# A change to a kernel

A Trainium2 kernel in Tile. Each change is traced through the code before it is run; then its result is given, and at the end why.

## The inputs

From the reference program:

~~~python
kernel_name = 'mk_cond_seq_d1_seqx_r2_beb6f3'
def setup_inputs(seed: int=0):
    np.random.seed(seed)
    _w = jnp.asarray
    def _rec_inputs():
        import jax
        import jax.numpy as jnp
        _rk = jax.random.key(seed)
        x = 1.648e-05 + 1 * jax.random.normal(jax.random.fold_in(_rk, 1), (2, 2048, 576), jnp.float32)
        _lenS = 2048 - jax.random.randint(jax.random.fold_in(_rk, 7), (2,), 0, max(1, 2048 // 4) + 1, jnp.int32)
        _lenS2 = 2048 - jax.random.randint(jax.random.fold_in(_rk, 8), (2,), 0, max(1, 2048 // 4) + 1, jnp.int32)
        cond_1152 = 0.00914911 + 1.00357 * jax.random.normal(jax.random.fold_in(_rk, 11), (2, 576), jnp.float32)
        return (x, cond_1152)
    x, cond_1152 = _rec_inputs()
    def _L0_cond_setup():
        import jax, jax.numpy as jnp
        import numpy as np
        HID = 576
        HEADS = 16
        HD = HID // HEADS
        MLP = int(HID * 4.0)
        def _ln(x, eps, gamma=None, beta=None):
            mu = jnp.mean(x, axis=-1, keepdims=True)
            var = jnp.mean(jnp.square(x - mu), axis=-1, keepdims=True)
            y = (x - mu) / jnp.sqrt(var + eps)
            if gamma is not None:
                y = y * gamma + beta
            return y
        key = jax.random.key(seed)
        ks = jax.random.split(key, 12)
        B, N, C = (8, 512, HID)
        s = lambda k, *sh: jax.random.normal(k, sh, dtype=jnp.float32) * 0.02
        return {'x': jax.random.normal(ks[0], (B, N, C), dtype=jnp.float32), 'c': jax.random.normal(ks[1], (B, C), dtype=jnp.float32), 'w_qkv': s(ks[2], C, 3 * C), 'b_qkv': jnp.zeros((3 * C,), jnp.float32), 'w_proj': s(ks[3], C, C), 'b_proj': jnp.zeros((C,), jnp.float32), 'qn_g': jnp.ones((HD,), jnp.float32), 'qn_b': jnp.zeros((HD,), jnp.float32), 'kn_g': jnp.ones((HD,), jnp.float32), 'kn_b': jnp.zeros((HD,), jnp.float32), 'w1': s(ks[4], C, MLP), 'b1': jnp.zeros((MLP,), jnp.float32), 'w2': s(ks[5], MLP, C), 'b2': jnp.zeros((C,), jnp.float32), 'w_ada': s(ks[6], C, 6 * C), 'b_ada': jnp.zeros((6 * C,), jnp.float32)}
    _L0_cond_all = _L0_cond_setup()
    _L0_cond_in = {k: v for k, v in _L0_cond_all.items() if k in ('w_qkv', 'b_qkv', 'w_proj', 'b_proj', 'qn_g', 'qn_b', 'kn_g', 'kn_b', 'w1', 'b1', 'w2', 'b2', 'w_ada', 'b_ada')}
    del _L0_cond_all
    return {'x': x, 'cond_1152': cond_1152, 'L0_cond_w_qkv': _L0_cond_in['w_qkv'], 'L0_cond_b_qkv': _L0_cond_in['b_qkv'], 'L0_cond_w_proj': _L0_cond_in['w_proj'], 'L0_cond_b_proj': _L0_cond_in['b_proj'], 'L0_cond_qn_g': _L0_cond_in['qn_g'], 'L0_cond_qn_b': _L0_cond_in['qn_b'], 'L0_cond_kn_g': _L0_cond_in['kn_g'], 'L0_cond_kn_b': _L0_cond_in['kn_b'], 'L0_cond_w1': _L0_cond_in['w1'], 'L0_cond_b1': _L0_cond_in['b1'], 'L0_cond_w2': _L0_cond_in['w2'], 'L0_cond_b2': _L0_cond_in['b2'], 'L0_cond_w_ada': _L0_cond_in['w_ada'], 'L0_cond_b_ada': _L0_cond_in['b_ada']}
~~~

## The kernel

This version passes the check below. Parts that the changes do not touch are left out, as marked.

~~~python
from contextlib import ExitStack, contextmanager
import concourse.bass as bass
import concourse.tile as tile
from concourse import mybir
from concourse.masks import make_identity
from concourse._compat import with_exitstack
F32 = mybir.dt.float32
F32R = mybir.dt.float32r
I32 = mybir.dt.int32
AF = mybir.ActivationFunctionType
ALU = mybir.AluOpType
AX = mybir.AxisListType
PSUM = bass.MemoryType.PSUM
P = 128
BOUND = 32.0
FULL = 4
NKC = FULL + 1
DIMS = 32
# ... lines 19 to 40 left out
):
    nc = tc.nc
    B, N, C = x.shape
    MLP = w1.shape[1]
    HD = qn_g.shape[0]
    H = C // HD
    NT = N // P
    NPAIR = H // 2
    HALF = C // 2
    BLK = 512
    NBLK = N // BLK
    TPB = BLK // P
# ... lines 53 to 56 left out
    const = ctx.enter_context(tc.tile_pool(name="const", bufs=1))
    dram = ctx.enter_context(tc.tile_pool(name="dram", bufs=1, space=bass.MemoryType.DRAM))
# ... lines 59 to 72 left out
    def opened(name, bufs=1, side="left"):
# ... lines 74 to 91 left out
    def halves(ap):
        return ap.rearrange("p (a f) -> p a f", a=2)
# ... lines 94 to 97 left out
    eps5 = const.tile([P, 1], F32, name="eps5")
# ... lines 99 to 102 left out
    with tc.tile_pool(name="bound", bufs=1, side="right") as bound:
# ... lines 104 to 114 left out
        product = bound.tile([1, 1], F32, name="product")
# ... lines 116 to 138 left out
        ps = bank()[:, :PART]
# ... lines 140 to 165 left out
        ps = ada_rows(was)
        rows = pool.tile([P, 384], F32, name="rows", bufs=1)
# ... lines 168 to 180 left out
        bb = pool.tile([P, 384], F32, name="rows", bufs=1)[:, :PART]
# ... lines 182 to 191 left out
        ps = ada_rows(was)
# ... lines 193 to 203 left out
        st = pool.tile([P, 2, 6], F32, name="st", bufs=2)
        for a in range(2):
            nc.vector.bn_stats(st[:, a, :], xt[:, a * HALF : (a + 1) * HALF])
        mv = pool.tile([P, 2], F32, name="mv", bufs=2)
# ... lines 208 to 210 left out
        rstd = pool.tile([P, 1], F32, name="rstd", bufs=2)
        nc.vector.reciprocal(rstd, std)
        return mv[:, 0:1], rstd
    def rows_normed(pool, xt, repeated=True):
        mean, rstd = rows_measured(pool, xt)
# ... lines 216 to 234 left out
        turned = s_tile()
# ... lines 236 to 258 left out
        st = pool.tile([P, 2, 6], F32, name="st")
        for a in range(2):
            nc.vector.bn_stats(st[:, a, :], xt[:, a * HALF : (a + 1) * HALF])
        mv = pool.tile([P, 2], F32, name="mv")
# ... lines 263 to 265 left out
        rstd = pool.tile([P, 1], F32, name="rstd")
# ... lines 267 to 271 left out
    def transposed(src, tail, apart=False):
        ps = s_tile()
# ... lines 274 to 278 left out
    def modulated(dst, src, which, b, apart=False):
# ... lines 280 to 295 left out
        return dict(bias=mod[:, which, k, b : b + 1], scale=mod[:, which + 1, k, b : b + 1])
    def last_modulated(dst, cols, t1, which, b):
        _, parts, tail = dst
# ... lines 299 to 326 left out
        for part in parts:
            part(outs, stationary, moving, part is parts[0])
    def attention_inputs(b, qk, vt, vv):
        with tc.tile_pool(name=f"a1_{b}", bufs=1) as a1, tc.tile_pool(name=f"a2_{b}", bufs=3) as a2:
# ... lines 331 to 338 left out
                xt = a2.tile([P, C], F32, name="xt")
# ... lines 340 to 365 left out
                sums = a2.tile([P, 2, H], F32, name="sums")
# ... lines 367 to 371 left out
                sq = a2.tile([P, 2, H, HD], F32, name="sq", bufs=2)
                nc.scalar.activation(sq.rearrange("p w h d -> p w (h d)"), qk[:, :, t, :], AF.Square)
                var = a2.tile([P, 2, H], F32, name="var")
                nc.vector.tensor_reduce(var, sq, AX.X, ALU.add)
                nc.scalar.activation(var, var, AF.Sqrt, bias=eps5, scale=1.0 / HD)
                inv = a2.tile([P, 2, H], F32, name="inv")
# ... lines 378 to 387 left out
    def attention(b, qk, vt):
        with tc.tile_pool(name=f"b1_{b}", bufs=1) as b1p, tc.tile_pool(name=f"b2_{b}", bufs=2) as b2p:
# ... lines 390 to 397 left out
            def by_feature(n, p, blk, dst, g):
                st = stage[n, blk % 2]
                src = qk[:, 1 if n == "k" else 0, blk * TPB : (blk + 1) * TPB, p * 2 * HD : (p + 1) * 2 * HD]
                nc.gpsimd.tensor_copy(
                    st[:, :, :, 0:HD], src.rearrange("p t (h d) -> p t h d", d=HD)
                )
                tp = s_tile()[:, 0, :]
                for i in range(TPB):
                    nc.tensor.transpose(
                        tp[:, i * P : (i + 1) * P], st[:, i].rearrange("p h e -> p (h e)"), ident
                    )
                nc.vector.tensor_scalar(dst, tp, gains[g], biases[g], ALU.mult, ALU.add)
# ... lines 410 to 413 left out
                        kts[p] = b2p.tile([P, N], F32, name="kt", bufs=3)
                    by_feature("k", p, i, kts[p][:, i * BLK : (i + 1) * BLK], "k")
                else:
                    qt = b2p.tile([P, BLK], F32, name="qt", bufs=5)
# ... lines 418 to 440 left out
                qt = b2p.tile([P, BLK], F32, name="qs")
# ... lines 442 to 470 left out
                inv = b2p.tile([P, TPB, 2], F32, name="inv")
# ... lines 472 to 506 left out
    def projection(b, qk):
        with tc.tile_pool(name=f"c1_{b}", bufs=1) as c1, tc.tile_pool(name=f"c2_{b}", bufs=3) as c2:
            wp = c1.tile([P, NKC, C], F32, name="wp")
            load_rows(wp, w_proj)
            g1, gb1 = gate_rows(c1, 0, b), gate_rows(c1, 1, b)
            def by_feature(t):
                ott = c2.tile([P, NKC, P], F32, name="ott")
                tail = c2.tile([P, 2, 64], F32, name="tail")
                nc.gpsimd.tensor_copy(
                    tail, qk[:, 0, t, 512:576].unsqueeze(1).to_broadcast([P, 2, 64])
                )
                t4, t1 = transposed(qk[:, 0, t, 0:512], tail.rearrange("p a e -> p (a e)"))
                nc.scalar.copy(ott[:, 0:4, :].rearrange("p k n -> p (k n)"), t4)
                nc.scalar.copy(ott[:, 4, :], t1[:, :P])
                return ott
            ott = by_feature(0)
            for t in range(NT):
                xt = c2.tile([P, C], F32, name="xt")
# ... lines 525 to 614 left out
    def head_rows(first, count=HD):
        at = first
# ... lines 617 to 620 left out
    def block_of_small():
        xs = {}
# ... lines 623 to 628 left out
        held, spare = {}, []
# ... lines 630 to 632 left out
            held["spare"] = outs.tile([P, 11, C], F32, name="spare")
# ... lines 634 to 648 left out
        def not_sooner(there):
            nc.vector.tensor_copy(met, there[0:1, 0:1])
# ... lines 651 to 671 left out
        def rows_chosen(work):
            at = {i: work.tile([P, P], F32, name=f"sel{i}") for i in range(2)}
# ... lines 674 to 692 left out
        def scaled(dst, part, rows, w, of_ends=0):
            gain, bias = (gb_at[rows, of_ends, i, w : w + 1] for i in range(2))
            nc.vector.tensor_scalar(dst, part, gain, bias, ALU.mult, ALU.add)
        def parted(ends, rows, w):
            low, sign = ((low_q, sign_q), (low_k, sign_k))[w]
            n = min(ends.shape[1], BLK)
            for c0 in range(0, ends.shape[1], n):
                part, up, value = ends[rows, c0 : c0 + n], high[rows, :n], ended[rows, :n]
# ... lines 701 to 705 left out
        def take_k(p):
# ... lines 707 to 710 left out
            src = lambda c: slice(c * N // 2, (c + 1) * N // 2)
# ... lines 712 to 718 left out
        def take_k_block(t0, t1):
            c, k0 = divmod(t0 * P, N // 2)
            dst, rows = slice(k0, k0 + (t1 - t0) * P), slice(64 * c, 64 * c + 64)
            rows_taken(nc.sync, km[0], ke[0], (c,), C, lambda c: slice(t0 * P, t1 * P), dst)
            def made():
                scaled(km[0][rows, dst], km[0][rows, dst], rows, 1)
                parted(ke[0][:, dst], rows, 1)
            return made
        def take_q(p, qb):
            i, full = qb % 2, slice(0, P)
            src = lambda c: slice(qb * BLK, (qb + 1) * BLK)
            rows_taken(nc.sync, qm[i], qe[i], range(2), p * 2 * HD, src, slice(0, BLK))
            return [lambda: scaled(qm[i], qm[i], full, 0), lambda: parted(qe[i], full, 0)]
        def last_chunk(dst, w, groups, f):
            src = w[512:576, :].rearrange("p (g a f) -> p g a f", g=groups, a=2)
            for a in range(2):
                nc.sync.dma_start(out=dst[64 * a : 64 * a + 64, :, :], in_=src[:, :, a, :])
        def centred(part):
            heads = part.rearrange("p k (h d) -> p k h d", d=HD)
            sums = xs["pool"].tile([P, FULL, H], F32, name="sums", bufs=1)[: part.shape[0], : part.shape[1], : heads.shape[2]]
# ... lines 739 to 741 left out
        saved = {}
# ... lines 743 to 748 left out
        def first_weights(then):
# ... lines 750 to 767 left out
            def ends_made(w):
                part = slice(w * C, (w + 1) * C)
# ... lines 770 to 772 left out
            sums = pool.tile([P, 4, 2, 3, HALF], F32, name="weight_sums")
            wq4_less = pool.tile([P, 3, HALF], F32R, name="wq4_less")
            raw_less = pool.tile([64, 3, HALF], F32, name="raw_less")
            def block(k, a):
                return wq[:, 2 * k : 2 * k + 2, :].rearrange("p k (w a f) -> p k w a f", w=3, a=2)[:, :, :, a, :]
            def sum_made(i):
                for k in range(2):
                    one, other = (
# ... lines 781 to 786 left out
            def ends_less():
                rows = raw.rearrange("p (w a f) -> p w a f", w=3, a=2)
                nc.vector.tensor_tensor(raw_less, rows[:, :, 1, :], rows[:, :, 0, :], ALU.subtract)
                weight_parts(wq4_less, raw_less)
            def sums_kept():
                saved["sums"] = dram.tile([P, 4, 2, 3, HALF], F32, name="sums_kept")
                saved["less"] = dram.tile([P, 3, HALF], F32, name="less_kept")
# ... lines 794 to 797 left out
            def bias_made():
# ... lines 799 to 802 left out
                saved["bq"] = dram.tile([2 * C], F32, name="bq_kept")
# ... lines 804 to 808 left out
            def kept():
                saved["wq"] = dram.tile([P, FULL, 2 * C], F32, name="wq_kept")
                saved["wq4"] = dram.tile([P, 3 * C], F32, name="wq4_kept")
# ... lines 812 to 825 left out
        def tile_loaded(src, queue):
            xt = xs["tiles"].pop(0)
            xs["tiles"].append(xt)
            queue.dma_start(out=xt[:, :C], in_=src)
            return xt
        def tile_normed(xt):
            return rows_normed(xs["pool"], xt)
        SQ = 32
        def tile_turned(xt, queue):
            rows_normed(xs["pool"], xt, repeated=False)
            return squares_turned(xt, queue)
        def squares_turned(xt, queue, squares=None):
            if squares is None:
                squares = xs["pool"].tile([P, C], F32, name="squares", bufs=xs["squares"])
            nc.vector.transpose(squares, xt[:, :C])
            xs["count"] = xs.get("count", 0) + 1
            turned = dram.tile([C, P], F32, name=f"turned{xs['count']}")
            by_square = turned.rearrange("(k d) (g j) -> g d k j", d=SQ, j=SQ)
            for g in range(P // SQ):
                queue.dma_start(
                    out=by_square[g], in_=squares[g * SQ : (g + 1) * SQ, :].rearrange("p (k j) -> p k j", j=SQ)
                )
            return turned
        def turned_loaded(dst, cols, turned, queue):
            full, parts, _ = dst
            queue.dma_start(out=full[:, :, cols], in_=turned[0:512, :].rearrange("(k p) n -> p k n", p=P))
            for r0 in (0, 64):
                queue.dma_start(out=parts[r0 : r0 + 64, 1, cols].bitcast(F32), in_=turned[512:576, :])
        def turned_modulated(dst, cols, which, b):
            full, parts, _ = dst
            for k in range(FULL):
                part = full[:, k, cols]
                nc.scalar.activation(part, part, AF.Identity, **affine(which, k, b))
            last_modulated(dst, cols, parts[:, 1, cols].bitcast(F32), which, b)
        def input_loaded(turned, queue, pool=None):
            xnt = part_tiles(pool, P, bufs=1) if pool else part_tiles(xs["pool"], P, bufs=3)
            turned_loaded(xnt, slice(0, P), turned, queue)
            return xnt
        def input_modulated(b, xnt):
            turned_modulated(xnt, slice(0, P), 0, b)
            return xnt
        def second_by_feature(rows):
            xnt = part_tiles(xs["pool"], P, bufs=3)
            t4, t1 = transposed(*rows)
            modulated_parts(xnt, slice(0, P), t4, t1[:, :P], 0, 0)
            return xnt
        def first_modulated():
            xnt = part_tiles(xs["pool"], P, bufs=3)
            modulated_parts(xnt, slice(0, P), x_first[:, :512], x_first[:, 512:], 0, 0)
            return xnt
        def inputs(b, weights, making, work, xnts, turned, loaded):
# ... lines 877 to 896 stand in the diff
                nc.vector.reciprocal(inv, var)
                heads = both[t][:, part].rearrange("p (h d) -> p h d", d=HD)
                nc.gpsimd.tensor_tensor(heads, heads, inv.unsqueeze(2).to_broadcast([P, n, HD]), ALU.mult)
            qk_rows["dram"] = dram.tile([2 * C, N], F32, name=f"qk{b}")
            by_square = qk_rows["dram"].rearrange("(k d) (t g j) -> t g d k j", d=SQ, g=P // SQ, j=SQ)
            NSQ = C // SQ
            def by_feature(t, w0=0, w1=2, ready=True, queue=nc.sync):
                begun = [*taken] if ready else []
# ... lines 905 to 911 stand in the diff
                        out=by_square[t, g][:, w0 * NSQ : w1 * NSQ, :],
                        in_=turned_qk[g * SQ : (g + 1) * SQ, part].rearrange("p (k j) -> p k j", j=SQ),
                    )
                for do in begun:
                    do()
                if t == TPB - 1 and w0 == 0:
                    taken.extend(take_q(0, 0))
                if t in key_blocks and w1 == 2:
                    taken.append(take_k_block(*key_blocks[t]))
            def product(w, t, ps=None, steps=(0, 1)):
                ps = ps or s_tile()
                full, parts, _ = xnts[t]
                for a in range(2):
                    f = slice(w * C + a * HALF, w * C + (a + 1) * HALF)
                    out_a = ps[:, a, :HALF]
                    for k in range(FULL) if 0 in steps else ():
                        nc.tensor.matmul(out_a, full[:, k, :], wq[:, k, f], start=k == 0, stop=False)
                    for i in range(2) if 1 in steps else ():
                        nc.tensor.matmul(out_a, parts[:, i, :], wq4[:, f], start=False, stop=i == 1)
                return ps
            def two_steps(w, t):
                ps = product(w, t, None, (0,))
                return product(w, t, ps, (1,))
# ... lines 935 to 943 stand in the diff
                        vv[:, t, :, 0:HD].rearrange("p (a h) d -> p a h d", a=2),
                        ps[:, :, :HALF].rearrange(heads, d=HD),
                        bias.rearrange(heads, d=HD),
                        ALU.add,
                    )
            def begun(t):
                if t + 4 < NT:
                    loaded[t + 4] = tile_loaded(x[b, (t + 4) * P : (t + 5) * P, :], nc.gpsimd)
                if t + 2 < NT and t + 2 not in xnts:
                    xnts[t + 2] = input_loaded(turned.pop(t + 2), nc.gpsimd)
            def turned_ahead(t):
                if t + 3 in loaded:
                    turned[t + 3] = tile_turned(loaded.pop(t + 3), nc.gpsimd)
            def modulated_ahead(t):
                if t + 1 < NT and t + 1 not in modulated:
                    input_modulated(b, xnts[t + 1])
            def bias_rows():
                spread = work.tile([P, 3, 2, HALF], F32R, name="bias_rows")
                ones = work.tile([P, P], F32R, name="ones")
                nc.gpsimd.memset(spread.bitcast(F32), 0.0)
                nc.gpsimd.memset(ones.bitcast(F32), 0.0)
                nc.gpsimd.memset(ones[0:2, :].bitcast(F32), 1.0)
                value, up = ended[0:2, :HALF], high[0:2, :HALF]
                for w in range(3):
                    first, second = (bq[0:2, w * C + a * HALF : w * C + (a + 1) * HALF] for a in range(2))
                    nc.vector.tensor_tensor(value, second, first, ALU.subtract)
                    for a, part in enumerate((first, value)):
                        nc.vector.tensor_scalar(up, part, sign_q[0:2, :], None, ALU.mult)
                        nc.vector.scalar_tensor_tensor(
                            spread[0:2, w, a, :], part, low_q[0:2, :], up.bitcast(F32), ALU.mult, ALU.add
                        )
                return spread, ones
            def seven_products(w, t0, operands):
                sums, less, spread, ones, more = operands
# ... lines 978 to 985 left out
                factors = {
                    1: (a11, by_block(0, 0)),
                    2: (a12, by_block(1, 0)),
                    3: (more[:, 2], by_block(1, 1)),
                    4: (a22, by_sum(3)),
                    5: (more[:, 0], by_sum(0)),
                    6: (more[:, 1], by_sum(1)),
# ... lines 993 to 996 left out
                for group in ((1,), (2, 6), (5, 7), (4, 3)):
                    ps = s_tile()
                    for a, m in enumerate(group):
# ... lines 1000 to 1004 left out
                        if m in (1, 5):
                            nc.tensor.matmul(out[m], ones, spread[:, w, int(m == 5), :], start=False, stop=True)
                        if m in tails:
                            i, w_ = tails[m]
                            for j in range(2):
                                nc.tensor.matmul(out[m], parts[i][:, j, :], w_, start=False, stop=j == 1)
# ... lines 1011 to 1020 stand in the diff
                    two = lambda ap: ap.rearrange("p t (h d) -> p t h d", d=HD)
                single = lambda ap: ap if w < 2 else ap.rearrange("p (h d) -> p h d", d=HD)
                both_t = slice(0, 2)
                spread_over = lambda ap: ap.unsqueeze(1).to_broadcast([P, 2, *ap.shape[1:]])
                tt = nc.vector.tensor_tensor
                return [
                    lambda: tt(dst(both_t, 0), two(out[2, 6]), spread_over(single(one)), ALU.add),
                    lambda: tt(dst(both_t, 1), two(out[5, 7]), spread_over(dst(1, 0)), ALU.add),
# ... lines 1029 to 1035 stand in the diff
                more = work.tile([P, 3, 2, P], F32, name="more", bufs=2)
                tt = nc.gpsimd.tensor_tensor
                tt(more[:, 0], c[:, 0:2, :], c[:, 2:4, :], ALU.add)
                tt(more[:, 1], more[:, 0], a[:, 0:2, :], ALU.subtract)
# ... lines 1040 to 1146 stand in the diff
            if b == 0:
                made, ends_made, bias_made, bias_spread, kept, summed = making
                done, modulated = 3, {0, 1, 2}
                ends_made(2)
                rows = {t: tile_normed(loaded.pop(t)) for t in (1, 2)}
                chosen = rows_chosen(work)
                bias_made()
                v = two_steps(2, 0)
                biased(2, v, 0)
                made(0)
                xnts[1] = second_by_feature(rows[1])
                bias_spread(True)
                v = product(2, 1)
                biased(2, v, 1)
                ends_made(0)
                xnts[2] = second_by_feature(rows[2])
                bias_spread(False)
                v = product(2, 2)
                biased(2, v, 2)
# ... lines 1166 to 1169 left out
                for t in range(done):
                    q = two_steps(0, t) if t == 0 else product(0, t)
# ... lines 1172 to 1229 left out
            taken = key_rows[-2:]
            return taken
        NG = NT // 4
        def attend(b, pool, hooks, key_rows):
# ... lines 1234 to 1265 left out
            def finish(p, qb, ot):
                den = pool.tile([P, BLK], F32, name="den")
                for h in range(2):
                    sums = den_dram[b, p, qb, h, :]
                    nc.sync.dma_start(out=sums.unsqueeze(0), in_=ot[64 * h + HD : 64 * h + HD + 1, :])
                    nc.sync.dma_start(out=den[64 * h : 64 * h + 64, :], in_=sums.partition_broadcast(64))
                def divided():
                    nc.vector.reciprocal(den, den)
                    nc.vector.tensor_tensor(ot, ot, den, ALU.mult)
                    cols = slice(qb * BLK, (qb + 1) * BLK)
                    for h in range(2):
                        for c, row, d, n in head_rows((2 * p + h) * HD):
                            for r in (row,) if c < FULL else (row, row + 64):
                                nc.sync.dma_start(
                                    out=held["qo"][r : r + n, c, cols], in_=ot[64 * h + d : 64 * h + d + n, :]
                                )
# ... lines 1282 to 1284 left out
            for p, qb, g in [*steps, (None, None, None)]:
# ... lines 1286 to 1291 left out
                if g == 1 and qb == 0 and p + 1 < NPAIR:
                    for i, do in enumerate(take_k(p + 1)):
                        later[3 + NG * i].append(do)
                if behind is not None:
# ... lines 1296 to 1302 left out
                    if bg == NG - 1:
                        later[2 if bp == NPAIR - 1 else 3].append(finish(bp, bqb, ot))
                if (p, qb, g) in hooks:
                    due = hooks[p, qb, g]() or []
                    later[1] = due[:1] + later[1]
                    later[2] = due[1:] + later[2]
                later.append([])
                for do in later.pop(0):
                    do()
                behind = (p, qb, g, pts)
            for do in [do for group in later for do in group]:
                do()
        def output_weights(b):
            pool, close = opened("wp", side="right")
            wp = pool.tile([P, FULL, C], F32, name="wp")
            wp4 = pool.tile([P, 1, HALF], F32, name="wp4")
# ... lines 1319 to 1345 stand in the diff
            if t < NT:
                not_sooner(spare[t % 2])
                nc.gpsimd.dma_start(out=spare[t % 2], in_=x[b, t * P : (t + 1) * P, :])
            if t > 0:
                rows = spare[(t - 1) % 2]
                nc.gpsimd.tensor_tensor(rows, rows, spare[2], ALU.add)
                nc.gpsimd.dma_start(out=x1_dram[b, (t - 1) * P : t * P, :], in_=rows)
        def outputs(b, weights, between, scratch, turned_of=lambda t: None):
            wp, wp4, g1, pool = weights
            x1s, to_turn = {}, []
            def residual(t):
                if t < NT:
                    x1s[t] = scratch[t % len(scratch)]
                    nc.gpsimd.dma_start(out=x1s[t], in_=x1_dram[b, t * P : (t + 1) * P, :])
            def evicted(ts):
                for t in ts:
                    product = pool.tile([P, C], F32, name="product", bufs=2)
                    nc.vector.tensor_tensor(halves(product), tiles[t % 4][:, :, :HALF], halves(g1), ALU.mult)
                    products.append((t, product))
            def summed():
                while to_turn:
                    turn, x1, scales = to_turn.pop(0)
                    normed = km[0][:, :C]
                    nc.vector.tensor_scalar(normed, x1, *scales, ALU.subtract, ALU.mult)
                    turn(normed)
                begun = []
                while products:
                    t, product = products.pop(0)
# ... lines 1374 to 1387 left out
            for t0 in range(0, NT, 4):
                tiles, sums = [], []
                for t in range(t0, t0 + 4):
# ... lines 1391 to 1394 left out
                    sums.append((
                        [ps[:, a, :HALF] for a in range(2)],
                        lambda k, a, t=t: held["qo"][:, k, t * P : (t + 1) * P],
                        lambda k, a: wp[:, k, a * HALF : (a + 1) * HALF] if k < FULL else wp4[:, 0, :],
                    ))
                    if t < t0 + 2:
                        whole(*sums[-1], True)
                summed()
                for i, sum_ in enumerate(sums):
# ... lines 1404 to 1407 left out
                whole(*sums[2], False)
                evicted((t0 + 2,))
                placed(t0 + 3)
                whole(*sums[3], False)
# ... lines 1412 to 1414 left out
        xnts, turned, loaded = {0: first_modulated()}, {}, {}
        def row_loaded(t, queue=nc.sync):
            loaded[t] = tile_loaded(x[0, t * P : (t + 1) * P, :], queue)
        weights, close_weights, making = first_weights(row_loaded)
        row_loaded(3, nc.gpsimd)
        for b in range(B):
# ... lines 1421 to 1426 stand in the diff
            close_work()
            close_outs = outs_opened()
            att, close_att = opened("att")
            close_psum()
            close_psum = opened_psum(b=8)
            km[1] = att.tile([P, N // 2], F32, name="km1")
            qm[1] = att.tile([P, BLK], F32, name="qm1")
            opening = {}
            def ada_opened():
                opening["ada"], opening["close"] = opened("ada_later", 2, side="right")
                opening["was"] = ada_weights(opening["ada"], GATES[0])
                opening["gates"] = gate_biases(opening["ada"], GATES[0], GATES[2])
            def ada_gates():
                gates(opening["was"], opening["gates"], *GATES[:2])
                opening["was"] = ada_weights(opening["ada"], LATER[0])
                opening["biases"] = feature_biases(opening["ada"], LATER[0], nc.sync)
            def ada_feature_rows():
                opening["rows"] = feature_rows(opening["ada"], opening["was"], opening["biases"])
            def ada_features():
                features(opening["rows"], LATER[1])
                opening["close"]()
            def output_opened():
                opening["wp"] = output_weights(b)
            hooks = {
                (4, 0, 1): output_opened,
            }
            hooks |= {
# ... lines 1454 to 1477 stand in the diff
                attend(b, att, hooks, left)
            close_att()
            close_psum()
            close_psum = opened_psum(s=4)
# ... lines 1482 to 1496 stand in the diff
        HF = NF // 2
        MH = MLP // 2
        PAIR = 2 * P
        NB = B * NBLK
        NPART = BLK // PAIR
        gelus = [dram.tile([NPART, P, NF, PAIR], F32, name=f"gelu{n}") for n in range(NB)]
        mx, close_mx = opened("mx")
        xnts = [
# ... lines 1505 to 1515 left out
        last_rows = held["spare"][0:64, 7:11, :].rearrange("p (a i) c -> p a (i c)", a=2)
        for i, (k, f) in enumerate(((0, 0), (0, 1), (1, 0), (1, 1))):
            nc.scalar.dma_start(
                out=wb[:, i],
                in_=w1[k * PAIR : (k + 1) * PAIR, f * MH : (f + 1) * MH].rearrange("(k p) f -> p k f", p=P),
# ... lines 1521 to 1568 left out
        ps_m1 = banks.tile([P, 2, PAIR], F32, name="one")
        def token_sums(n):
            a = xnts[n % 2][0]
            a00, a01, a10, a11 = (a[:, 2 * k : 2 * k + 2, t * PAIR : (t + 1) * PAIR] for t in range(2) for k in range(2))
            nc.vector.tensor_tensor(ss[1], a10, a11, ALU.add)
            nc.vector.tensor_tensor(ss[2], ss[1], a00, ALU.subtract)
            nc.vector.tensor_tensor(a10, a00, a10, ALU.subtract)
            nc.vector.tensor_tensor(ss[4], a01, ss[2], ALU.subtract)
        def sums_of(side):
            flat = ps_m[side].rearrange("p b c -> p (b c)")
# ... lines 1579 to 1615 left out
        def gelu_stored(n, f, side):
            cs = css[side]
            flat = ps_m[side].rearrange("p b c -> p (b c)")
# ... lines 1619 to 1628 left out
            for i in range(2):
                part = cs[:, 2 * i : 2 * i + 2, :]
# ... lines 1631 to 1633 left out
        def ahead(job):
            n, f = divmod(job, HF)
            def at(**offsets):
# ... lines 1637 to 1641 left out
            for what, todo in at(turn=-2, read=0, modulate=1, load=-5):
                m, i = todo
                block, cols = xnts[m % 2], slice(i * P, (i + 1) * P)
# ... lines 1645 to 1666 left out
        rows_ahead = {}
        for i in (1, 2):
            nc.vector.memset(xs["tiles"][0][0:1, 0:1], 0.0)
# ... lines 1670 to 1789 left out
def kernel(**inputs):
# ... lines 1791 to 1807 left out
    for name, a in laid_out.items():
        a = _np.ascontiguousarray(a)
        arrays[f"in_{name}_dram"] = a
        args.append(nc.dram_tensor(f"in_{name}_dram", a.shape, _mybir.dt.from_np(a.dtype), kind="ExternalInput").ap())
    args.append(nc.dram_tensor("out_0_dram", given["x"].shape, _mybir.dt.float32, kind="ExternalOutput").ap())
# ... lines 1813 to 1816 left out
~~~

## The check

Each version is built for the chip and then run in the instruction-level simulator with its race detector on. The run must end, and the outputs must be finite and agree with the reference within bounds. A version can fail by a data race, a semaphore race, a deadlock, NaN or inf, wrong values, a read of memory that it has not written, or a refusal by the build. The simulator fills memory that was never written with NaN and refuses most reads of bytes that still belong to an earlier tile. Tile gives a tile its slot at its first write; tiles of one tag take their slots in the order in which the code first writes them, while other ready work may be reordered; a deadlock over slots is found when the kernel is built.

## Change 1, to the kernel above

~~~diff
--- before.py
+++ after.py
@@ -877,20 +877,16 @@
             wq, wq4, bq = weights
             both, squares, taken = {}, {}, []
             key_blocks = {3: (0, 4), 7: (4, 8), 11: (8, 12), NT - 2: (12, 14), NT - 1: (14, NT)}
-            def square_place(t, w0, w1):
-                first = t % 2 if b and w1 - w0 == 1 else w0
-                return slice(first * C, (first + w1 - w0) * C)
             def squared(t, w0=0, w1=2):
-                at = (t, w0) if w0 == 0 and w1 == 2 else (t // 2, w0) if b else (t, w0)
-                if squares.get("t") != at:
-                    squares.update(t=at, sq=work.tile([P, 2 * C], F32, name="sq", bufs=1))
-                part, place = slice(w0 * C, w1 * C), square_place(t, w0, w1)
-                nc.scalar.activation(squares["sq"][:, place], both[t][:, part], AF.Square)
+                if squares.get("t") != (t, w0):
+                    squares.update(t=(t, w0), sq=work.tile([P, 2 * C], F32, name="sq", bufs=1))
+                part = slice(w0 * C, w1 * C)
+                nc.scalar.activation(squares["sq"][:, part], both[t][:, part], AF.Square)
             def head_scale(t, w0=0, w1=2):
                 n, part = (w1 - w0) * H, slice(w0 * C, w1 * C)
                 var = work.tile([P, 2 * H], F32, name="var", bufs=2)[:, :n]
                 nc.vector.tensor_reduce(
-                    var, squares["sq"][:, square_place(t, w0, w1)].rearrange("p (h d) -> p h d", d=HD), AX.X, ALU.add
+                    var, squares["sq"][:, part].rearrange("p (h d) -> p h d", d=HD), AX.X, ALU.add
                 )
                 nc.scalar.activation(var, var, AF.Sqrt, bias=eps5, scale=1.0 / HD)
                 inv = work.tile([P, 2 * H], F32, name="inv", bufs=2)[:, :n]
@@ -905,7 +901,7 @@
                 if ready:
                     taken.clear()
                 part = slice(w0 * C, w1 * C)
-                turned_qk = work.tile([P, 2 * C], F32, name="turned_qk", bufs=3 - b)
+                turned_qk = work.tile([P, 2 * C], F32, name="turned_qk", bufs=3)
                 nc.vector.transpose(turned_qk[:, part], both[t][:, part])
                 for g in range(P // SQ):
                     queue.dma_start(
@@ -935,9 +931,10 @@
             def biased(w, ps, t):
                 bias = halves(bq[:, w * C : (w + 1) * C])
                 if w < 2:
-                    if t not in both:
+                    if b == 0 and t not in both:
                         both[t] = work.tile([P, 2 * C], F32, name="both", bufs=4)
-                    nc.vector.tensor_tensor(halves(both[t][:, w * C : (w + 1) * C]), ps[:, :, :HALF], bias, ALU.add)
+                    rows = both[w, t] if b else both[t][:, w * C : (w + 1) * C]
+                    nc.vector.tensor_tensor(halves(rows), ps[:, :, :HALF], bias, ALU.add)
                 else:
                     heads = "p a (h d) -> p a h d"
                     nc.vector.tensor_tensor(
@@ -1011,10 +1008,9 @@
                 return out
             def combined(w, t0, out):
                 one = work.tile([P, HALF], F32, name="one", bufs=2)
-                nc.scalar.copy(one, out[1])
                 if w < 2:
-                    dst = lambda t, a: pairs[t0][:, t, w * C + a * HALF : w * C + (a + 1) * HALF]
-                    form = "p t f -> p t f"
+                    pair = pairs[w]
+                    dst = lambda t, a: pair[:, t, a * HALF : (a + 1) * HALF]
                     two = lambda ap: ap
                 else:
                     dst = lambda t, a: vv[:, t0 : t0 + 2, a * H // 2 : (a + 1) * H // 2, 0:HD][:, t]
@@ -1029,7 +1025,7 @@
                     lambda: tt(dst(1, 0), dst(1, 1), single(out[4]), ALU.subtract),
                     lambda: tt(dst(1, 1), dst(1, 1), single(out[5]), ALU.add),
                     lambda: tt(dst(0, 1), dst(0, 1), single(out[3]), ALU.add),
-                ]
+                ], lambda: nc.scalar.copy(one, out[1])
             pairs = {}
             def token_sums(t0):
                 a, c = xnts[t0][0], xnts[t0 + 1][0]
@@ -1040,107 +1036,130 @@
                 tt(c[:, 0:2, :], a[:, 0:2, :], c[:, 0:2, :], ALU.subtract)
                 tt(more[:, 2], a[:, 2:4, :], more[:, 1], ALU.subtract)
                 return more
-            def row_begun(t):
-                if t < NT:
-                    loaded[t] = tile_loaded(x[b, t * P : (t + 1) * P, :], nc.gpsimd)
             def features_begun(t):
-                if t < NT:
+                if t < NT and t not in xnts:
                     xnts[t] = input_loaded(turned.pop(t), nc.gpsimd, work if t % 4 == 3 else None)
-            def turn_begun(t):
-                if t < NT:
-                    turned[t] = tile_turned(loaded.pop(t), nc.gpsimd)
+            def pair_opened(w, t0):
+                pairs[w] = work.tile([P, 2, C], F32, name="pair", bufs=4)
+                both.update({(w, t0 + t): pairs[w][:, t, :] for t in range(2)})
+            def flat(w):
+                return pairs[w].rearrange("p t f -> p (t f)")
+            def finishing(w, t0):
+                pair = flat(w)
+                n = 2 * H
+                held_ = {}
+                def squares_made():
+                    held_["sq"] = work.tile([P, 2 * C], F32, name="sq", bufs=1)
+                    nc.scalar.activation(held_["sq"], pair, AF.Square)
+                def summed_up():
+                    var = held_["var"] = work.tile([P, n], F32, name="var", bufs=2)
+                    nc.vector.tensor_reduce(var, held_["sq"].rearrange("p (h d) -> p h d", d=HD), AX.X, ALU.add)
+                def rooted():
+                    nc.scalar.activation(held_["var"], held_["var"], AF.Sqrt, bias=eps5, scale=1.0 / HD)
+                def divided():
+                    inv = work.tile([P, n], F32, name="inv", bufs=2)
+                    nc.vector.reciprocal(inv, held_["var"])
+                    heads = pair.rearrange("p (h d) -> p h d", d=HD)
+                    nc.gpsimd.tensor_tensor(heads, heads, inv.unsqueeze(2).to_broadcast([P, n, HD]), ALU.mult)
+                def turned_out():
+                    turned_qk = work.tile([P, 2 * C], F32, name="turned_qk", bufs=2)
+                    nc.vector.transpose(turned_qk, pair)
+                    for t in range(2):
+                        for g in range(P // SQ):
+                            (nc.gpsimd if 2 * t + g == 5 else nc.sync).dma_start(
+                                out=by_square[t0 + t, g][:, w * NSQ : (w + 1) * NSQ, :],
+                                in_=turned_qk[g * SQ : (g + 1) * SQ, t * C : (t + 1) * C].rearrange(
+                                    "p (k j) -> p k j", j=SQ
+                                ),
+                            )
+                    if w == 1:
+                        if t0 % 4 == 2 and t0 < NT - 2:
+                            taken.append(take_k_block(t0 - 2, t0 + 2))
+                        elif t0 >= NT - 4:
+                            taken.append(take_k_block(t0, t0 + 2))
+                    elif t0 == TPB - 2:
+                        taken.extend(take_q(0, 0))
+                return squares_made, summed_up, rooted, divided, turned_out
+            def rows_made():
+                while taken:
+                    taken.pop(0)()
             def in_pairs():
                 sums = work.tile([P, 4, 2, 3, HALF], F32, name="weight_sums")
                 less = work.tile([P, 3, HALF], F32R, name="wq4_less")
-                nc.sync.dma_start(out=sums, in_=saved["sums"])
                 nc.sync.dma_start(out=less.bitcast(F32), in_=saved["less"])
-                row_begun(4)
-                row_begun(5)
-                pairs[0] = work.tile([P, 2, 2 * C], F32, name="pair", bufs=2)
-                both.update((t, pairs[0][:, t, :]) for t in range(2))
-                for t in range(2):
-                    input_modulated(b, xnts[t + 1])
-                    features_begun(t + 2) if t + 2 not in xnts else None
-                    q, k = product(0, t), product(1, t)
-                    biased(0, q, t)
-                    turn_begun(t + 3)
-                    biased(1, k, t)
-                    if t == 1:
-                        turn_begun(5)
-                        row_begun(6)
-                        row_begun(7)
-                    if t > 0:
-                        head_scale(t - 1)
-                    v = product(2, t)
-                    biased(2, v, t)
-                    squared(t)
-                    if t == 0:
-                        spread, ones = bias_rows()
+                for w in (1, 0, 2):
+                    nc.sync.dma_start(out=sums[:, :, :, w, :], in_=saved["sums"][:, :, :, w, :])
+                spread, ones = bias_rows()
+                for w in (1, 0):
+                    pair_opened(w, 0)
+                features_begun(3)
+                k = product(1, 0)
+                biased(1, k, 0)
+                input_modulated(b, xnts[2])
+                q = product(0, 0)
+                biased(0, q, 0)
+                v = product(2, 0)
+                biased(2, v, 0)
+                k = product(1, 1)
+                biased(1, k, 1)
                 input_modulated(b, xnts[3])
                 more = token_sums(2)
+                ks, kr, kq, kd, kt = finishing(1, 0)
+                ks(), kr(), kq(), kd()
+                q = product(0, 1)
+                biased(0, q, 1)
+                qs, qr, qq, qd, qt = finishing(0, 0)
+                qs(), qr(), qq()
+                kt()
+                qd()
+                v = product(2, 1)
+                biased(2, v, 1)
+                rest = [qt]
                 for t0 in range(2, NT, 2):
                     last = t0 == NT - 2
                     operands = sums, less, spread, ones, more
-                    pairs[t0] = work.tile([P, 2, 2 * C], F32, name="pair", bufs=2)
                     for t in range(2):
-                        both[t0 + t] = pairs[t0][:, t, :]
                         features_begun(t0 + 2 + t)
-                    out = seven_products(1, t0, operands)
-                    do = combined(1, t0, out)
-                    if t0 == 2:
-                        head_scale(1)
-                    turn_begun(t0 + 4)
+                    pair_opened(1, t0)
+                    do, copied = combined(1, t0, seven_products(1, t0, operands))
+                    copied()
+                    for step in rest:
+                        step()
                     do[0]()
-                    by_feature(t0 - 2, ready=not last)
                     do[1]()
-                    by_feature(t0 - 1, ready=not last)
                     do[2](), do[3](), do[4]()
+                    ks, kr, kq, kd, kt = finishing(1, t0)
+                    ks()
+                    pair_opened(0, t0)
+                    do, copied = combined(0, t0, seven_products(0, t0, operands))
+                    copied()
+                    kr(), kq()
+                    do[0]()
+                    kd()
                     if not last:
                         for t in range(2):
                             input_modulated(b, xnts[t0 + 2 + t])
-                    if last:
-                        squared(t0, 1, 2)
-                        squared(t0 + 1, 1, 2)
-                    out = seven_products(0, t0, operands)
-                    do = combined(0, t0, out)
+                        more = token_sums(t0 + 2)
+                    do[1]()
+                    kt()
+                    do[2](), do[3](), do[4]()
+                    qs, qr, qq, qd, qt = finishing(0, t0)
+                    qs()
+                    do, copied = combined(2, t0, seven_products(2, t0, operands))
+                    copied()
+                    qr(), qq()
+                    do[0]()
+                    qd()
+                    do[1]()
                     if not last:
-                        more = token_sums(t0 + 2)
-                        turn_begun(t0 + 5)
-                        row_begun(t0 + 6)
-                        row_begun(t0 + 7)
-                        for i in range(5):
-                            do[i]()
-                        squared(t0)
-                        out = seven_products(2, t0, operands)
-                        do = combined(2, t0, out)
-                        do[0]()
-                        do[1]()
-                        head_scale(t0)
-                        squared(t0 + 1)
-                        do[2](), do[3](), do[4]()
-                        head_scale(t0 + 1)
+                        rows_made()
+                        rest = [*do[2:], qt]
                         continue
-                    head_scale(t0, 1, 2)
-                    do[0]()
-                    head_scale(t0 + 1, 1, 2)
-                    do[1]()
-                    by_feature(t0, 1, 2, ready=False)
-                    do[2](), do[3](), do[4]()
-                    by_feature(t0 + 1, 1, 2, ready=False, queue=nc.gpsimd)
-                    for t in range(2):
-                        squared(t0 + t, 0, 1)
                     key_rows = [*taken]
                     for ready in key_rows[:-2]:
                         ready()
-                    out = seven_products(2, t0, operands)
-                    do = combined(2, t0, out)
-                    head_scale(t0, 0, 1)
-                    do[0]()
-                    head_scale(t0 + 1, 0, 1)
-                    do[1]()
-                    by_feature(t0, 0, 1, ready=False)
+                    qt()
                     do[2](), do[3](), do[4]()
-                    by_feature(t0 + 1, 0, 1, ready=False)
                     return key_rows[-2:]
             modulated = {0}
             done = 0
@@ -1319,27 +1338,27 @@
             nc.sync.dma_start(out=wp, in_=w_proj[0:512, :].rearrange("(k p) f -> p k f", p=P))
             last_chunk(wp4, w_proj, 1, HALF)
             return (wp, wp4, gate_rows(pool, 0, b), pool), close
-        def rows_begun(tiles):
-            st = xs["pool"].tile([P, 2, 6], F32, name="st", bufs=2)
-            mv = xs["pool"].tile([P, len(tiles), 2], F32, name="mvs", bufs=1)
-            rstd = xs["pool"].tile([P, len(tiles)], F32, name="rstds", bufs=1)
-            def load(i):
-                xt, src, _ = tiles[i]
-                not_sooner(xt)
-                nc.gpsimd.dma_start(out=xt, in_=src)
-            def measure(i):
+        def rows_ahead(src):
+            mv = xs["pool"].tile([P, NT, 2], F32, name="mvs", bufs=1)
+            rstd = xs["pool"].tile([P, NT], F32, name="rstds", bufs=1)
+            rows = lambda t: spare[3 + t % 4]
+            def load(t):
+                not_sooner(rows(t))
+                nc.gpsimd.dma_start(out=rows(t), in_=src(t))
+            def measure(t):
+                st = xs["pool"].tile([P, 2, 6], F32, name="st", bufs=2)
                 for a in range(2):
-                    nc.vector.bn_stats(st[:, a, :], tiles[i][0][:, a * HALF : (a + 1) * HALF])
-                nc.vector.bn_aggr(mv[:, i, :], st.rearrange("p a s -> p (a s)"))
-            def turn():
+                    nc.vector.bn_stats(st[:, a, :], rows(t)[:, a * HALF : (a + 1) * HALF])
+                nc.vector.bn_aggr(mv[:, t, :], st.rearrange("p a s -> p (a s)"))
+            def root():
                 nc.scalar.activation(rstd, mv[:, :, 1], AF.Sqrt, bias=eps6)
                 nc.vector.reciprocal(rstd, rstd)
-                turned = []
-                for i, (xt, _, squares) in enumerate(tiles):
-                    nc.vector.tensor_scalar(xt, xt, mv[:, i, 0:1], rstd[:, i : i + 1], ALU.subtract, ALU.mult)
-                    turned.append(squares_turned(xt, (nc.scalar, nc.sync, nc.gpsimd)[i % 3], squares))
-                return turned
-            return load, measure, turn
+            def turn(t):
+                nc.vector.tensor_scalar(
+                    rows(t), rows(t), mv[:, t, 0:1], rstd[:, t : t + 1], ALU.subtract, ALU.mult
+                )
+                return squares_turned(rows(t), nc.gpsimd, spare[7 + t % 4])
+            return load, measure, root, turn
         def residual_begun(b, t):
             if t == 0:
                 nc.gpsimd.dma_start(out=spare[2], in_=gate_dram[1, b, :].partition_broadcast(P))
@@ -1421,6 +1440,7 @@
             work, close_work = opened("work", side="right")
             with tc.manual_schedule(
                 engines={mybir.EngineType.DVE, mybir.EngineType.SP, mybir.EngineType.Pool}
+                | ({mybir.EngineType.Activation} if b else set())
             ):
                 left = inputs(b, weights, making, work, xnts, turned, loaded)
             close_weights()
@@ -1454,24 +1474,26 @@
                 (3 + t // NBLK, t % NBLK, 3): lambda t=t: residual_begun(b, t) for t in range(NT + 1)
             }
             if b + 1 < B:
-                begun = [(spare[5 + t], x[b + 1, t * P : (t + 1) * P, :], spare[8 + t]) for t in range(3)]
-                def rows_opened():
-                    opening["begun"] = rows_begun(begun)
-                    for i in range(len(begun)):
-                        opening["begun"][0](i)
-                def rows_turned():
-                    opening["turned"] = opening["begun"][2]()
-                hooks |= {(7, 1, 1): rows_opened, (None, None, None): rows_turned}
-                hooks |= {
-                    (7, 2, (0, 1, 3)[i]): lambda i=i: opening["begun"][1](i) for i in range(len(begun))
-                }
-            if b == 0:
+                opening["turned"] = {}
+                load, measure, root, turn = rows_ahead(lambda t: x[b + 1, t * P : (t + 1) * P, :])
+                def turned_early(t):
+                    opening["turned"][t] = turn(t)
+                def also(block, g, do):
+                    at = (*divmod(block, NBLK), g)
+                    before = hooks.get(at)
+                    hooks[at] = (lambda: (before(), do())[0]) if before else do
                 hooks |= {
                     (0, 2, 1): ada_opened,
                     (1, 0, 2): ada_gates,
                     (2, 0, 2): ada_feature_rows,
                     (2, 0, 3): ada_features,
                 }
+                for t in range(NT):
+                    also(3 + t // 2, t % 2, lambda t=t: load(t))
+                    also(4 + t // 2, 1 + t % 2, lambda t=t: measure(t))
+                    also(14 + t, 0, lambda t=t: load(t))
+                    also(14 + t, 1, lambda t=t: turned_early(t))
+                also(13, 0, root)
             with tc.manual_schedule(
                 engines={mybir.EngineType.DVE, mybir.EngineType.Pool, mybir.EngineType.Activation}
             ):
@@ -1482,15 +1504,14 @@
             wp, close_wp = opening["wp"]
             if b + 1 < B:
                 weights, close_weights, making = kept_weights()
-                xnts = {t: input_loaded(opening["turned"][t], nc.sync) for t in range(2)}
-                turned, loaded = {2: opening["turned"][2]}, {}
+                turned, loaded = opening["turned"], {}
+                xnts = {t: input_loaded(turned.pop(t), nc.sync) for t in range(3)}
                 first = []
                 def turned_of(t):
                     squares = spare[8 + t % 3]
                     return (lambda x1: first.append(squares_turned(x1, nc.gpsimd, squares))) if t <= TPB else None
                 with tc.manual_schedule(engines={mybir.EngineType.DVE}):
-                    outputs(b, wp, {12: [lambda: input_modulated(b + 1, xnts[0])]}, spare[:8], turned_of)
-                loaded[3] = tile_loaded(x[b + 1, 3 * P : 4 * P, :], nc.gpsimd)
+                    outputs(b, wp, {12 + t: [lambda t=t: input_modulated(b + 1, xnts[t])] for t in range(2)}, spare[:8], turned_of)
                 close_wp()
                 close_outs()
         close_kv()
~~~

### Trace

1. Hunks in order.
 - `squared`/`head_scale`: `square_place` goes; `sq` is keyed `(t, w0)`.
 - `by_feature`: `turned_qk` has `bufs=3`.
 - `biased`: for b=1 it writes `both[w, t]`.
 - `combined`: pair per w; returns `(list, copied)`.
 - The b=1 input loop: `pair_opened`, `finishing`, `rows_made`, new order; tags `pair` (4), `sq` (1), `var`, `inv`, `turned_qk` (2), `one` (2), and the PSUM tag of `s_tile`.
 - `rows_begun` becomes `rows_ahead`: `mvs`, `rstds`, `spare[3..10]`.
 - Activation joins the manual schedule for b=1.
 - Hooks: 16 loads, measures, reloads and turns, and one root.
 - After attention: `xnts` 0..2 come from `turned`; `between` has keys 12 and 13; `loaded[3]` is dropped.

2. b=0 helpers. With b=0 the old `square_place` gave `slice(w0*C, w1*C)`, the same as `part`, and `3 - b` was 3. `both[t]` is still opened for b=0. `form` was a plain local with no reader in the printed code. These close.

3. Pool sizes. Old `pair`: 2 x 2 x 1152 x 4 = 18432 B. New: 4 x 2 x 576 x 4 = 18432 B. `turned_qk` and `sq` keep their sizes for b=1. `mvs` grows from 24 to 128 B and `rstds` from 12 to 64 B. The total cannot be formed; growth is small.

4. Hooks. N=2048 gives NT=16 and NBLK=4. First pass: load t at block 3+t//2, g=t%2; measure t at block 4+t//2, g=1+t%2. Slot 3+t%4: load 4 comes at (1,1,0), after measure 0 at (1,0,1). Load 5 at (1,1,1) follows measure 1 at (1,0,2). Measure 15 is at block 11, g=2; `root` is at block 13, g=0, so all 16 `mv` columns exist when it reads them. Second pass: load t at block 14+t, g=0, turn at g=1; t=15 gives block 29 = (7,1), inside 32 blocks.
 Does a key overwrite another? `also` composes: (4,0,1) holds `output_opened` and turn 2; (1,0,2) holds `ada_gates` and measure 1; (2,0,2) holds `ada_feature_rows` and measure 9. Residual hooks use g=3 and meet none of them. `before` and `do` belong to each call of `also`, and `[0]` gives None for those functions, so `or []` holds.

5. Names. `def rows_ahead` is in the same scope as the later `rows_ahead = {}`, but its only call is inside the b loop, before that line. `src` reads `b` late; it is called while b is 0.

6. `spare`. Turned squares use 7..10, rows 3..6, residuals 0..2: disjoint. `not_sooner(rows(t))` reads `there[0:1, 0:1]` of `spare[3]` and `spare[4]` before their first load. Before the change it read 0, 1, 5, 6 and 7. Is that element written first? The lines after `held["spare"] = ...` are left out; this stays open. Rereading a slot before reload orders the DMA behind DVE, and Tile orders the write after that read.

7. `xnts` slots. Xs-pool tiles run 0,1,2,4,5,6,8...; t%4==3 goes to `work`. At t0=2, tile 4 takes the slot of 0, last read by `product(2, 0)`, already traced; 5 takes that of 1, last read by `product(2, 1)`. At t0=4, tile 6 takes that of 2 and 7 that of 3, last read by `seven_products(2, 2, ...)`, traced. At t0=14, `features_begun(16)` does nothing. `turned` has 0..15: 0..2 are popped outside and 3..15 here. Tiles 2 onward are modulated in `in_pairs`; 0 and 1 are modulated in `outputs`. Whether `between` is looked up at 13 lies in lines left out.

8. `finishing(1, 0)`: both rows of `pairs[1]` are written by `biased(1, k, 0)` and `biased(1, k, 1)` before `ks()`. `flat` has 1152 columns = 32 heads of 36, matching `n = 2 * H`. For w=0, `biased(0, q, 1)` precedes `qs()`. All shapes agree. The gpsimd multiply touches SBUF only, which the Trainium skill's PSUM page requires of that engine.

9. `turned_out`: 576/32 = 18 squares per token tile, so no 32-block straddles t. The DMA takes columns `t*C:(t+1)*C` into rows `w*18:(w+1)*18` of `by_square[t0+t, g]`. `2 * t + g == 5` only for t=1, g=3. Every square is written once.
 Key blocks: t0=2 gives (0,4), 6 gives (4,8), 10 gives (8,12), 12 gives (12,14), 14 gives (14,16); each follows the `kt` that wrote its tokens. `take_q(0, 0)` is called in `qt` of t0=2, after `qt` of t0=0; tokens 0..511 are complete.

10. PSUM and the delayed `rest`. Four `s_tile` slots, four groups. `seven_products(1, t0+2)` is traced before `do[2:]` of the earlier w=2, so groups 3 and 4 find slots still to be read. Is that a cycle? The new group 1 needs the slot freed by the old `copied()`, group 2 that freed by the old `do[0]`; both were traced. Group 3 waits on PE for the old `do[3]`. On DVE that step comes after `rows_made` and before any read of a new group; on Activation the new `copied()` needs only group 1. `qt` needs `qd`, which Pool issued earlier. Nothing needed by `rest` waits for new groups 3 or 4. No cycle.

11. Activation in order, a middle trip: copied(w1), `ks`, copied(w0), `kq`, modulations, `qs`, copied(w2), `qq`. copied(w0) needs PE group 1, whose slot copied(w1) freed. `kq` needs `kr`, which needs `ks`. `qs` takes the single `sq` after `kr`, already traced. `one` alternates two slots; each is read only in `do[0]`. `pair` tile five (w1, t0=4) replaces (w1, 0), whose `kt` is traced; tile six replaces (w0, 0), whose `qt` ran in `rest`. `turned_qk` waits only for DMAs. This closes.

12. Last trip. `rows_made()` at t0=12 already runs the (12,14) block, so `key_rows` at t0=14 has one entry, (14,16). `key_rows[:-2]` is empty and `key_rows[-2:]` returns one function where two were returned before. No data step is lost. How `attend` takes `key_rows` is left out; an indexed second entry would break, a slice or loop would not.

13. Weighing. Printed lines give no race, cycle or wrong index. The riskiest new access is the reuse of PSUM slots before `rest` is traced, closed by `for step in rest: step()` standing before the new `do[0]()`. Open points lie in lines left out: the first read of `spare[3]`, key 13, and the length of `key_rows`. The forecast is a pass, with doubt from those three.

Verdict before the run: it passes the check (chance of passing: 69 in 100).

### Result

The version passed the check. It also gave the right result on a Trainium2 chip.

## Why change 1 passed

A near version read memory that it had not written, or went out of bounds:

~~~text
RuntimeError: Attempt to read data for sbuf tensor mvs_1816 (id: 277) accessed memory that's potentially conflicting with
  - neg_80 (line 108, id: 11)
~~~

From that version to this one:

~~~diff
--- before.py
+++ after.py
@@ -1483,4 +1483,10 @@
                     before = hooks.get(at)
                     hooks[at] = (lambda: (before(), do())[0]) if before else do
+                hooks |= {
+                    (0, 2, 1): ada_opened,
+                    (1, 0, 2): ada_gates,
+                    (2, 0, 2): ada_feature_rows,
+                    (2, 0, 3): ada_features,
+                }
                 for t in range(NT):
                     also(3 + t // 2, t % 2, lambda t=t: load(t))
@@ -1489,11 +1495,4 @@
                     also(14 + t, 1, lambda t=t: turned_early(t))
                 also(13, 0, root)
-            if b == 0:
-                hooks |= {
-                    (0, 2, 1): ada_opened,
-                    (1, 0, 2): ada_gates,
-                    (2, 0, 2): ada_feature_rows,
-                    (2, 0, 3): ada_features,
-                }
             with tc.manual_schedule(
                 engines={mybir.EngineType.DVE, mybir.EngineType.Pool, mybir.EngineType.Activation}
~~~

The deciding rule comes from the code. `hooks |= {...}` replaces the value of an existing key, while `also` keeps it by wrapping: `before = hooks.get(at)` and `lambda: (before(), do())[0]`.

`measure(t)` goes to block `4 + t // 2` with g `1 + t % 2`. So `measure(1)` lands on (1, 0, 2) and `measure(9)` on (2, 0, 2). These are also the keys of `ada_gates` and `ada_feature_rows`.

The passing version merges the ada dictionary before the `for t in range(NT)` loop, so `also` finds those two entries and runs both functions. `measure` then fills all 16 columns of `mvs`. `root`, at block 13, reads `mv[:, :, 1]` after the last measure, at block 11.

The near version merged the same dictionary after the loop. Two measures vanished, and columns 1 and 9 of `mvs` were never written. The message names a read of `mvs_1816` on bytes that conflict with `neg_80`, an earlier tile. The reader is likely `root`, the first instruction traced that reads `mvs` across all columns. The message names neither the instruction nor the columns.

The keys (0, 2, 1) and (2, 0, 3) meet no `also` entry, so those two were harmless in either order.

The trace in hindsight. Step 4 decided it: it asks "Does a key overwrite another?" and puts measure 1 on (1,0,2) and measure 9 on (2,0,2), beside the ada hooks. It does not spell out that the dictionary must be merged before the `also` calls. Step 13 ranks the PSUM reuse as riskiest, but the near failure sits in step 4's subject.

The recount agrees: 18432 B for `pair` both ways, `mvs` 24 to 128 B, measure 15 at block 11, turn 15 at block 29.

Steps 6, 7 and 12 left doubts on left-out lines: the first read of `spare[3]`, key 13 in `between`, and the single entry of `key_rows`. The pass shows that none stops the simulator run; the chip result was right as well.

To carry over. When work is added to a table of hooks by a wrapping helper, list every key that a plain dictionary merge also sets and check that the merge stands before the wrapping calls. Then count that each column read by the collecting instruction still has its writer.
